# Splitting the second-phase butterfly and down-projection steps into smaller pieces at new schedule positions

A Trainium2 kernel in raw Bass, reviewed for correctness before it was run.

## The reference

~~~python
import numpy as np
import jax
import jax.numpy as jnp
def _softmax(x, axis=-1):
    return jax.nn.softmax(x, axis=axis)
def _gelu(x):
    return jax.nn.gelu(x, approximate=True)
def _silu(x):
    return jax.nn.silu(x)
def _sigmoid(x):
    return jax.nn.sigmoid(x)
def _layernorm(x, axis=-1, eps=1e-05):
    m = jnp.mean(x, axis=axis, keepdims=True)
    v = jnp.var(x, axis=axis, keepdims=True)
    return (x - m) / jnp.sqrt(v + eps)
def _scatter_add(tgt, idx, src, axis=0):
    return tgt.at[idx].add(src)
def _segment_sum(src, seg, n):
    return jax.ops.segment_sum(src, seg, n)
kernel_name = 'mk_flamingo_gated_d1_seqx_r4_4ce9b4'
def setup_inputs(seed: int=0):
    np.random.seed(seed)
    _w = jnp.asarray
    def _rec_inputs():
        import jax
        import jax.numpy as jnp
        _rk = jax.random.key(seed)
        x = -7.109e-05 + 0.9999 * jax.random.normal(jax.random.fold_in(_rk, 1), (4, 512, 512), jnp.float32)
        _lenS = 512 - jax.random.randint(jax.random.fold_in(_rk, 7), (4,), 0, max(1, 512 // 4) + 1, jnp.int32)
        _lenS2 = 512 - jax.random.randint(jax.random.fold_in(_rk, 8), (4,), 0, max(1, 512 // 4) + 1, jnp.int32)
        _ctx_2048P = jax.random.normal(jax.random.fold_in(_rk, 11), (4, 16, 512), jnp.float32)
        _ctx_2048c = jax.random.dirichlet(jax.random.fold_in(_rk, 511), 0.3 * jnp.ones((16,), jnp.float32), (4, 512))
        _ctx_2048t = jnp.einsum('bsk,bkd->bsd', _ctx_2048c, _ctx_2048P)
        _ctx_2048t = _ctx_2048t * jax.lax.rsqrt(jnp.mean(jnp.square(_ctx_2048t)) + 1e-12) * 0.953939
        ctx_2048 = -3.05549e-07 + 0.0199987 * (_ctx_2048t + 0.3 * jax.random.normal(jax.random.fold_in(_rk, 611), (4, 512, 512), jnp.float32))
        _g = jax.random.normal(jax.random.fold_in(_rk, 9001), (2, 1), jnp.float32)
        _g = jnp.sign(_g) * jnp.maximum(jnp.abs(_g), 1.0) + (_g == 0) * 1.0
        g_xattn = _g[0]
        g_ffn = _g[1]
        return (x, ctx_2048, g_xattn, g_ffn)
    x, ctx_2048, g_xattn, g_ffn = _rec_inputs()
    def _L0_xattn_setup():
        import jax, jax.numpy as jnp
        import numpy as np
        FP8_MAX = 448.0
        ACT_EPS = 0.0001
        W_EPS = 1e-06
        BLK = 128
        def quant_dequant_act_1x128(x):
            E, M, K = x.shape
            xb = x.reshape(E, M, K // BLK, BLK)
            amax = jnp.max(jnp.abs(xb), axis=-1, keepdims=True)
            safe = jnp.maximum(amax, ACT_EPS)
            q = (xb * (FP8_MAX / safe)).astype(jnp.float8_e4m3fn)
            return (q.astype(jnp.float32) * (safe / FP8_MAX)).reshape(E, M, K)
        def quant_dequant_weight_128x128(w):
            E, N, K = w.shape
            wb = w.reshape(E, N // BLK, BLK, K // BLK, BLK)
            amax = jnp.max(jnp.abs(wb), axis=(2, 4), keepdims=True)
            safe = jnp.maximum(amax, W_EPS)
            q = (wb * (FP8_MAX / safe)).astype(jnp.float8_e4m3fn)
            return (q.astype(jnp.float32) * (safe / FP8_MAX)).reshape(E, N, K)
        key = jax.random.key(seed)
        kx, kw = jax.random.split(key)
        E, M, K, N = (8, 1024, 512, 512)
        x = jax.random.normal(kx, (E, M, K), dtype=jnp.float32)
        weight = jax.random.normal(kw, (E, N, K), dtype=jnp.float32) * 0.02
        return {'x': x, 'weight': weight}
    _L0_xattn_all = _L0_xattn_setup()
    _L0_xattn_in = {k: v for k, v in _L0_xattn_all.items() if k in ()}
    del _L0_xattn_all
    def _L0_ffn_setup():
        import jax, jax.numpy as jnp
        import numpy as np
        EPS = 1e-05
        def fwht(x):
            orig_shape = x.shape
            n = orig_shape[-1]
            x = x.reshape(-1, n)
            h = 1
            while h < n:
                x = x.reshape(-1, n // (2 * h), 2, h)
                a, b = (x[:, :, 0, :], x[:, :, 1, :])
                x = jnp.stack([a + b, a - b], axis=2).reshape(-1, n)
                h *= 2
            return (x * (1.0 / np.sqrt(n))).reshape(orig_shape)
        def act_quant(x):
            scale = 127.0 / jnp.clip(jnp.max(jnp.abs(x), axis=-1, keepdims=True), EPS)
            q = jnp.clip(jnp.round(x * scale), -128.0, 127.0) / scale
            return x + jax.lax.stop_gradient(q - x)
        def weight_quant(w):
            scale = jnp.clip(jnp.mean(jnp.abs(w)), EPS)
            q = jnp.clip(jnp.round(w / scale), -1.0, 1.0) * scale
            return w + jax.lax.stop_gradient(q - w)
        def h_bitlinear(x, w):
            xq = act_quant(fwht(x))
            wq = weight_quant(w)
            return jnp.einsum('bsh,oh->bso', xq, wq)
        key = jax.random.key(seed)
        k1, k2, k3, k4 = jax.random.split(key, 4)
        H, I = (512, 2048)
        B, S = (2, 512)
        hidden_states = jax.random.normal(k1, (B, S, H), dtype=jnp.float32)
        w_gate = jax.random.normal(k2, (I, H), dtype=jnp.float32) * 0.02
        w_up = jax.random.normal(k3, (I, H), dtype=jnp.float32) * 0.02
        w_down = jax.random.normal(k4, (H, I), dtype=jnp.float32) * 0.02
        return {'hidden_states': hidden_states, 'w_gate': w_gate, 'w_up': w_up, 'w_down': w_down}
    _L0_ffn_all = _L0_ffn_setup()
    _L0_ffn_in = {k: v for k, v in _L0_ffn_all.items() if k in ('w_gate', 'w_up', 'w_down')}
    del _L0_ffn_all
    return {'x': x, 'ctx_2048': ctx_2048, 'g_xattn': g_xattn, 'g_ffn': g_ffn, 'L0_ffn_w_gate': _L0_ffn_in['w_gate'], 'L0_ffn_w_up': _L0_ffn_in['w_up'], 'L0_ffn_w_down': _L0_ffn_in['w_down']}
def reference(x, ctx_2048, g_xattn, g_ffn, L0_ffn_w_gate, L0_ffn_w_up, L0_ffn_w_down):
    import jax
    import jax.numpy as jnp
    def _L0_xattn_ref(x, weight):
        import jax, jax.numpy as jnp
        import numpy as np
        FP8_MAX = 448.0
        ACT_EPS = 0.0001
        W_EPS = 1e-06
        BLK = 128
        def quant_dequant_act_1x128(x):
            E, M, K = x.shape
            xb = x.reshape(E, M, K // BLK, BLK)
            amax = jnp.max(jnp.abs(xb), axis=-1, keepdims=True)
            safe = jnp.maximum(amax, ACT_EPS)
            q = (xb * (FP8_MAX / safe)).astype(jnp.float8_e4m3fn)
            return (q.astype(jnp.float32) * (safe / FP8_MAX)).reshape(E, M, K)
        def quant_dequant_weight_128x128(w):
            E, N, K = w.shape
            wb = w.reshape(E, N // BLK, BLK, K // BLK, BLK)
            amax = jnp.max(jnp.abs(wb), axis=(2, 4), keepdims=True)
            safe = jnp.maximum(amax, W_EPS)
            q = (wb * (FP8_MAX / safe)).astype(jnp.float8_e4m3fn)
            return (q.astype(jnp.float32) * (safe / FP8_MAX)).reshape(E, N, K)
        xq = quant_dequant_act_1x128(x)
        wq = quant_dequant_weight_128x128(weight)
        return jnp.einsum('emk,enk->emn', xq, wq)
    def _L0_ffn_ref(hidden_states, w_gate, w_up, w_down):
        import jax, jax.numpy as jnp
        import numpy as np
        EPS = 1e-05
        def fwht(x):
            orig_shape = x.shape
            n = orig_shape[-1]
            x = x.reshape(-1, n)
            h = 1
            while h < n:
                x = x.reshape(-1, n // (2 * h), 2, h)
                a, b = (x[:, :, 0, :], x[:, :, 1, :])
                x = jnp.stack([a + b, a - b], axis=2).reshape(-1, n)
                h *= 2
            return (x * (1.0 / np.sqrt(n))).reshape(orig_shape)
        def act_quant(x):
            scale = 127.0 / jnp.clip(jnp.max(jnp.abs(x), axis=-1, keepdims=True), EPS)
            q = jnp.clip(jnp.round(x * scale), -128.0, 127.0) / scale
            return x + jax.lax.stop_gradient(q - x)
        def weight_quant(w):
            scale = jnp.clip(jnp.mean(jnp.abs(w)), EPS)
            q = jnp.clip(jnp.round(w / scale), -1.0, 1.0) * scale
            return w + jax.lax.stop_gradient(q - w)
        def h_bitlinear(x, w):
            xq = act_quant(fwht(x))
            wq = weight_quant(w)
            return jnp.einsum('bsh,oh->bso', xq, wq)
        gate = h_bitlinear(hidden_states, w_gate)
        up = h_bitlinear(hidden_states, w_up)
        return h_bitlinear(jax.nn.silu(gate) * up, w_down)
    x = x + jnp.tanh(g_xattn[0]) * _L0_xattn_ref(_layernorm(x, axis=-1), ctx_2048)
    x = x + jnp.tanh(g_ffn[0]) * _L0_ffn_ref(_layernorm(x, axis=-1), L0_ffn_w_gate, L0_ffn_w_up, L0_ffn_w_down)
    return x
_drawn_inputs = setup_inputs
def setup_inputs(seed=0):
    import zlib
    import numpy as np
    out = dict(_drawn_inputs(seed))
    spreads = {}
    factors = {}
    for name, (base, spread) in spreads.items():
        noise = np.random.default_rng([zlib.crc32(name.encode()), seed]).standard_normal(out[name].shape)
        drawn = base * np.exp(spread * noise) if base else spread * noise
        out[name] = jnp.asarray(drawn.astype(out[name].dtype))
    for name, factor in factors.items():
        out[name] = (out[name] * factor).astype(out[name].dtype)
    return out
~~~

## The kernel before

This version passed the check below.

Parts that the change does not touch are left out, as marked.

~~~python
from contextlib import ExitStack
import concourse.bass as bass
from concourse import mybir
F32 = mybir.dt.float32
F32R = mybir.dt.float32r
BF16 = mybir.dt.bfloat16
I32 = mybir.dt.int32
ALU = mybir.AluOpType
ACT = mybir.ActivationFunctionType
AX_X = mybir.AxisListType.X
ROUND = 12582912.0
E4M3_ROUND = 1572864.0
E4M3_MIN = 2.0 ** -6
EXPONENT = 0x7F800000
def gated_cross_block(nc, x, ctx_in, g_xattn, g_ffn, w_gate, w_up, w_down, hadamard, identity, out):
    P = 128
    B, S, D = x.shape
    FF = w_gate.shape[0]
    NT = B * S // P
    TB = S // P
    KB = D // P
    OB = FF // P
    CH = 2 * P
    NC = B * S // CH
    HP = OB // 2
    NM = 3
    WG = OB * KB // 8
    ABS_PARTS = 4
    FREE = 2
    assert (P, TB, KB, OB) == (128, 4, 4, 16) and D == 512 and B == 4
    EPS_LN = 1e-5
    C1 = float(D) ** -0.5
# ... lines 33 to 39 left out
    with es:
        def sb(name, shape, dt=F32):
            return es.enter_context(nc.sbuf_tensor(name, shape, dt))
        def sem(name):
            return es.enter_context(nc.semaphore(name))
# ... lines 45 to 97 left out
        bank = [es.enter_context(nc.psum_tensor(f"bank{i}", [P, 512], F32)) for i in range(8)]
# ... lines 99 to 119 left out
        (gate_done, up_done, scaled_done, silu_done, a_done, hi_done, lo_done, had_done, ytmp_done, bit2_done,
         bit1a_done, bit1b_done, bit0_done, am2_done, tm2_done, rec2_done, sq2_done, s2_done, z_done, zq_done,
         trz_done, zqT_done, down_done, final_done) = [sem(n) for n in (
             "gate_done up_done scaled_done silu_done a_done hi_done lo_done had_done ytmp_done bit2_done "
             "bit1a_done bit1b_done bit0_done am2_done tm2_done rec2_done sq2_done s2_done z_done zq_done "
             "trz_done zqT_done down_done final_done").split()]
        settled = {e.engine: sem(f"settled_{k}") for k, e in (("pool", nc.gpsimd), ("act", nc.scalar), ("dve", nc.vector))}
        def ctx_live(b):
# ... lines 128 to 146 left out
        def unit(c, h, lag):
            u = HP * c + h - lag
            return None if isinstance(c, int) and not 0 <= u < HP * NC else (u, (h - lag) % 2)
        def tiles_at(c, pos, step):
            for i in range(2):
                lag = 1 + PLACES[step][i] // (2 * HP)
                if PLACES[step][i] % (2 * HP) == pos and not (isinstance(c, int) and not 0 <= c - lag < NC):
                    yield c - lag, 2 * (c - lag) + i, i, lag % 2
        def blocks(ap, k=KB):
# ... lines 156 to 160 left out
        def _(sp):
            def load_weights(m):
                for k in range(4):
                    need(sp, wz_done, ABS_PARTS * (m - 1) + k + 1)
                    if k == 3:
                        need(sp, wtr_done, m and FREE + WG * (m - 1) + 1)
                    part = w_v[m][:, k, :] if m == 2 else w_v[m][:, 4 * k:4 * k + 4, :]
                    sp.dma_start(raw[:, 2048 * k:2048 * (k + 1)], part).then_inc(w_loaded, 16)
            sp.dma_start(ctx_raw[:, :, :], ctx_v[0]).then_inc(ctx_loaded, 16)
            sp.dma_start(x_all[:, 0:TB, :], x_v[0]).then_inc(x_loaded, 16)
# ... lines 171 to 182 left out
            with sp.Fori(0, NT) as n:
                sp.wait_ge(final_done, FREE + n + 1)
                sp.dma_start(out_v[:, bass.ds(n, 1), :], x_all[:, bass.ds(n, 1), :]).then_inc(out_stored, 16)
            sp.wait_ge(out_stored, 16 * NT)
        @block.gpsimd
        def _(pool):
# ... lines 189 to 193 left out
            def round_up(n, q):
                pool.wait_ge(mg_done, n + 1)
                need(pool, tr1_done, n - 1)
                pool.tensor_tensor(t_r[:, q], v_r[:, q], xn_r[:, q], ALU.add).then_inc(t_done, 1)
            def butterflies(n, q):
                h, f = h2_r[:, q], bf_r[:, q]
                pool.wait_ge(h2_done, n + 1)
                need(pool, yqb_done, n - 1)
                pool.tensor_tensor(f[:, 0:256], h[:, 0:256], h[:, 256:512], ALU.add)
                pool.tensor_tensor(f[:, 256:512], h[:, 0:256], h[:, 256:512], ALU.subtract).then_inc(bfa_done, 1)
                pool.wait_ge(bfa_done, n + 1)
                h4 = h.rearrange("p (a c n) -> p a c n", a=2, c=2)
                f4 = f.rearrange("p (a c n) -> p a c n", a=2, c=2)
                pool.tensor_tensor(h4[:, :, 0], f4[:, :, 0], f4[:, :, 1], ALU.add)
                pool.tensor_tensor(h4[:, :, 1], f4[:, :, 0], f4[:, :, 1], ALU.subtract).then_inc(bfb_done, 1)
            def to_codes(n, q):
                pool.wait_ge(yq_done, FREE + n + 1)
                need(pool, trq_done, FREE + n)
                settle(pool)
                pool.tensor_scalar(yq_b[:, :], bf_r[:, q], 1.0, -ROUND, ALU.mult, ALU.add).then_inc(yqb_done, 1)
            def ctx_round_up(b, r):
                pool.wait_ge(cmg_done, TB * b + r + 1)
                pool.tensor_tensor(ctx_raw[:, r, :], ctx_raw[:, r, :], ctx_e[:, r % 2, :],
                                   ALU.add).then_inc(ct_done, 1)
            def w_codes(m, g):
                pool.wait_ge(wclamp_done, ABS_PARTS * m + g // 2 + 1)
                if g > 0:
                    pool.wait_ge(wcode_done, WG * m + g)
                else:
                    pool.wait_ge(wz_done, ABS_PARTS * m + ABS_PARTS)
                settle(pool)
                pool.tensor_scalar(codes_at(g), work[:, 1024 * g:1024 * (g + 1)], 1.0, -ROUND,
                                   ALU.mult, ALU.add).then_inc(wcode_done, 1)
            def phase1(b, weights, weights_last, ctx_next):
                for j in range(TB):
                    if j == 0 and ctx_live(b):
                        ctx_round_up(b, 1)
                    if t := tile(b, j, 2):
                        rsqrt(*t[:2], var2, rstd2, var2_done, rstd2_done, h2_done)
                    if t := tile(b, j, 0):
                        round_up(*t[:2])
                    if t := tile(b, j, -1):
                        rsqrt(*t[:2], var1, rstd1, var1_done, rstd1_done, xn_done)
                    if weights and j == 3:
                        w_codes(b, 0)
                        w_codes(b, 1)
                    if t := tile(b, j, 2):
                        butterflies(*t[:2])
                    if j == 0 and ctx_live(b):
                        ctx_round_up(b, 2)
                    if t := tile(b, j, 3):
                        to_codes(*t[:2])
                    if j == 0 and ctx_live(b):
                        ctx_round_up(b, 3)
                    if weights_last and j == 0:
                        w_codes(b - 1, 6)
                        w_codes(b - 1, 7)
                    if j == 3 and ctx_next:
                        ctx_round_up(b + 1, 0)
                    if weights and j == 3:
                        for g in range(2, 6):
                            w_codes(b, g)
            nc.gpsimd.memset(minus_half, -0.5).then_inc(power_made, 1)
            for count in (rot_done, yq_done, trq_done, xqT_done, wev_act, wev_dve, wtr_done, trz_done, zqT_done,
                          down_done, final_done):
                pool.nop().then_inc(count, FREE)
            pool.wait_ge(power_made, 1)
            rsqrt(0, 0, var1, rstd1, var1_done, rstd1_done, 0)
            ctx_round_up(0, 0)
            phase1(0, True, False, True)
            with pool.Fori(1, B - 1) as b:
                phase1(b, True, True, True)
            phase1(B - 1, False, True, False)
            phase1(B, False, False, False)
            def low_part(u, s):
                pool.wait_ge(hi_done, u + 1)
                need(pool, had_done, u - 1)
                pool.tensor_tensor(lo[:, s, :], abuf[:, s], hi[:, s, :].bitcast(F32), ALU.subtract).then_inc(lo_done, 1)
            def bit1_sums(n, i, par):
                y = y_par[par][:, i].rearrange("p (g c n) -> p g c n", g=4, c=2)
                z = zbuf[:, i].rearrange("p (g c n) -> p g c n", g=4, c=2)
                pool.wait_ge(bit2_done, 2 * (n - i) + 4)
                need(pool, zq_done, n - 1)
                pool.tensor_tensor(z[:, :, 0], y[:, :, 0], y[:, :, 1], ALU.add).then_inc(bit1a_done, 1)
            def z_codes(n, i):
                pool.wait_ge(z_done, n + 1)
                need(pool, trz_done, FREE + 2 * (n - 1))
                settle(pool)
                pool.tensor_scalar(zq[:, i], zbuf[:, i], 1.0, -ROUND, ALU.mult, ALU.add).then_inc(zq_done, 1)
            def chunk(c, par):
                for pos in range(2 * HP):
                    h = pos // 2
                    if pos % 2 == 1 and (t := unit(c, h, 1)):
                        low_part(*t)
                    for _, n, i, back in tiles_at(c, pos, "bit1 sums"):
                        bit1_sums(n, i, par ^ back)
                    for _, n, i, back in tiles_at(c, pos, "codes"):
                        z_codes(n, i)
            chunk(0, 0)
            chunk(1, 1)
            with pool.Fori(1, NC // 2) as e:
                chunk(2 * e, 0)
                chunk(2 * e + 1, 1)
            chunk(NC, 0)
            chunk(NC + 1, 1)
        @block.scalar
        def _(act):
            act.dma_start(g_in[0:1, 0:1], g_xattn.rearrange("(a n) -> a n", a=1)).then_inc(g_loaded, 16)
            act.dma_start(g_in[0:1, 1:2], g_ffn.rearrange("(a n) -> a n", a=1)).then_inc(g_loaded, 16)
            act.dma_start(ident[:, :], identity).then_inc(const_loaded, 16)
            act.dma_start(had[:, :], hadamard).then_inc(const_loaded, 16)
            act.wait_ge(gates_spread, 1)
            act.activation(tg, bank[7][:, 0:2], ACT.Tanh).then_inc(gates_made, 1)
            def dequant(n, q):
                act.wait_ge(q_done, n + 1)
                for k in range(KB):
                    last = act.activation(t_r[:, q, P * k:P * (k + 1)], v_r[:, q, P * k:P * (k + 1)], ACT.Copy,
                                          scale=dq4[q][:, k:k + 1])
                last.then_inc(xdq_done, 1)
            def keep_xT(n, q):
                act.wait_ge(tr1_done, n + 1)
                need(act, attn_done, n)
                act.activation(turned_x[:, :], bank[2][:, :], ACT.Copy).then_inc(xT_done, 1)
            def keep_h2T(n, q):
                act.wait_ge(tr2_done, n + 1)
                need(act, rot_done, FREE + n)
                act.activation(turned_h[:, :], bank[4][:, :], ACT.Copy).then_inc(h2T_done, 1)
            def quant(n, q):
                act.wait_ge(sq1_done, n + 1)
                act.activation(bf_r[:, q], bank[5][:, :], ACT.Copy, scale=sq1[q], bias=ROUND).then_inc(yq_done, 1)
            def keep_xqT(n, q):
                act.wait_ge(trq_done, FREE + n + 1)
                settle(act)
                act.activation(xqT[:, :, bass.ds(P * n, P)],
                               blocks(bank[6][:, 0:256].bitcast(BF16)), ACT.Copy).then_inc(xqT_done, 1)
            def keep_wT(b, r):
                act.wait_ge(ctr_done, TB * b + r + 1)
                need(act, attn_done, TB * b)
                codes = bank[7][:, 0:256].bitcast(BF16)
                for k in range(KB):
                    last = act.activation(wT[:, k, P * r:P * (r + 1)], codes[:, P * k:P * (k + 1)], ACT.Copy,
                                          scale=cdq[:, KB * r + k:KB * r + k + 1])
                last.then_inc(wT_act, 1)
            def w_abs(m, parts):
                act.wait_ge(w_loaded, 64 * m + 64)
                need(act, wtr_done, FREE + WG * m - 3)
                settle(act)
                for k in parts:
                    last = act.activation(work[:, 1024 * k:1024 * (k + 1)].bitcast(BF16),
                                          raw[:, 2048 * k:2048 * (k + 1)], ACT.Abs, accum_out=wpart[:, k:k + 1])
                last.then_inc(wabs_done, 1)
            def w_round(m, k):
                act.wait_ge(winv_done, m + 1)
# ... lines 347 to 402 left out
            def keep_ytmp(u, m, s):
                act.wait_ge(had_done, u + 1)
                need(act, bit2_done, m - 1)
                act.activation(ytmp[:, s], bank[4][:, :], ACT.Copy).then_inc(ytmp_done, 1)
            def z_round(n, i, par):
                act.wait_ge(sq2_done, n + 1)
                act.activation(zbuf[:, i], y_par[par][:, i], ACT.Copy, scale=sq2[i], bias=ROUND).then_inc(z_done, 1)
            def keep_zqT(n, i, g):
                act.wait_ge(trz_done, FREE + 2 * n + g + 1)
                need(act, down_done, FREE + n - 1)
                act.activation(zqT[:, i, 1024 * g:1024 * (g + 1)], bank[6][:, :].bitcast(BF16),
                               ACT.Copy).then_inc(zqT_done, 1)
            def chunk(c, par):
                for pos in range(2 * HP):
                    h = pos // 2
                    if pos % 2 == 0 and (t := unit(c, h, 0)):
                        silu(*t)
                    if pos % 2 == 1:
                        if t := unit(c, h, 1):
                            high_part(*t)
                        if h % 2 == 1 and (t := unit(c, h, 3)):
                            keep_ytmp(t[0], 4 * c + (h - 3) // 2, (h - 3) // 2 % 2)
                    for _, n, i, back in tiles_at(c, pos, "round"):
                        z_round(n, i, par ^ back)
                    for g in range(2):
                        for _, n, i, back in tiles_at(c, pos, f"keep {g}"):
                            keep_zqT(n, i, g)
            chunk(0, 0)
# ... lines 431 to 437 left out
        def _(dve):
# ... lines 439 to 455 left out
            def variance1(n, q):
                dve.wait_ge(mv1_done, n + 1)
                dve.tensor_scalar(var1[q], mv1[q][:, 1:2], EPS_LN, None, ALU.add).then_inc(var1_done, 1)
            def norm1(n, q):
                dve.wait_ge(rstd1_done, n + 1)
                need(dve, q_done, n - 1)
                dve.tensor_scalar(xn_r[:, q], xt(n), mv1[q][:, 0:1], rstd1[q], ALU.subtract,
                                  ALU.mult).then_inc(xn_done, 1)
            def block_max1(n, q):
# ... lines 465 to 489 left out
            def round_down(n, q):
                dve.wait_ge(t_done, n + 1)
                dve.tensor_tensor(v_r[:, q], t_r[:, q], xn_r[:, q], ALU.subtract).then_inc(q_done, 1)
            def first_sum(n, q):
                dve.wait_ge(attn_done, n + 1)
                dve.scalar_tensor_tensor(xt(n), bank[3][:, :], tg[:, 0:1], xt(n), ALU.mult, ALU.add).then_inc(x1_done, 1)
            def stats2(n, q):
                dve.wait_ge(x1_done, n + 1)
# ... lines 498 to 503 left out
            def variance2(n, q):
                dve.wait_ge(mv2_done, n + 1)
                dve.tensor_scalar(var2[q], mv2[q][:, 1:2], EPS_LN, None, ALU.add).then_inc(var2_done, 1)
            def norm2(n, q):
                dve.wait_ge(rstd2_done, n + 1)
                need(dve, tr2_done, n - 1)
                dve.tensor_scalar(h2_r[:, q], xt(n), mv2[q][:, 0:1], rstd2[q], ALU.subtract,
                                  ALU.mult).then_inc(h2_done, 1)
            def row_max(n, q):
# ... lines 513 to 557 left out
            def ctx_round_down(b, r):
                dve.wait_ge(ct_done, TB * b + r + 1)
                need(dve, ctr_done, TB * (b - 1) + r + 1)
                dve.tensor_tensor(ctx_codes[:, r, :], ctx_raw[:, r, :], ctx_e[:, r % 2, :],
                                  ALU.subtract).then_inc(cq_done, 1)
            def keep_wT(b, r):
                dve.wait_ge(ctr_done, TB * b + r + 1)
# ... lines 565 to 567 left out
            def w_total(m):
                dve.wait_ge(wabs_done, 3 * m + 3)
                dve.tensor_reduce(wtot, wpart, AX_X, ALU.add).then_inc(wtot_done, 1)
            def w_scale(m):
                col = wscale[:, m:m + 1] if isinstance(m, int) else wscale[:, bass.ds(m, 1)]
# ... lines 573 to 672 left out
            ctx_block_max(0)
            ctx_scales(0)
            ctx_quantise(0, 0)
            ctx_quantise(0, 1)
            phase1(0, True, False, True)
            with dve.Fori(1, B - 1) as b:
                phase1(b, True, True, True)
            phase1(B - 1, False, True, False)
            phase1(B, False, False, False)
            dve.tensor_scalar(kg, wscale[:, 0:1], C1 / 127.0, None, ALU.mult).then_inc(k_done, 1)
            dve.tensor_scalar(ku, wscale[:, 1:2], C1 * C2 / 127.0, None, ALU.mult).then_inc(k_done, 1)
            dve.tensor_scalar(kd, wscale[:, 2:3], tg[:, 1:2], 1.0 / 127.0, ALU.mult, ALU.mult).then_inc(k_done, 1)
            dve.wait_ge(k_done, 3)
            dve.tensor_scalar(s1g, m_all, kg, None, ALU.mult).then_inc(s1g_done, 1)
            dve.tensor_scalar(zs, m_all, ku, None, ALU.mult).then_inc(zs_done, 1)
            dve.wait_ge(s1g_done, 1)
            dve.wait_ge(zs_done, 1)
            dve.tensor_scalar(zs127, zs, 127.0, None, ALU.mult).then_inc(zs_done, 1)
            dve.wait_ge(trq_done, FREE + NT)
            for k in range(4):
                s = k % 2
                need(dve, s1b_spread, k - 1)
                for j in range(TB):
                    last = dve.tensor_scalar(ring[3 + s][:, 0, P * j:P * (j + 1)], ident[:, :],
                                             s1g[:, TB * k + j:TB * k + j + 1], None, ALU.mult)
                last.then_inc(diag_done, 1)
            def scale_gate(c, u, s):
                g = bank[s][:, :].rearrange("p (k n) -> p k n", k=2)
                sc = s1b[:, bass.ds(CH * c, CH)].unsqueeze(1).to_broadcast([P, 2, CH])
                dve.wait_ge(gate_done, u + 1)
                need(dve, a_done, u - 1)
                dve.tensor_tensor(tbuf[:, s].rearrange("p (k n) -> p k n", k=2), g, sc, ALU.mult).then_inc(scaled_done, 1)
            def times_up(u, s):
                dve.wait_ge(silu_done, u + 1)
                dve.wait_ge(up_done, u + 1)
                need(dve, lo_done, u - 1)
                dve.tensor_tensor(abuf[:, s], bank[2 + s][:, :], tbuf[:, s], ALU.mult).then_inc(a_done, 1)
            def bit2(c, m, s, k, par):
                y = y_par[par].rearrange("p i (h g n) -> p i h g n", h=2, g=8)
                odd = bank[5][:, :].rearrange("p (i h n) -> p i h n", i=2, h=2)
                even = ytmp[:, s].rearrange("p (i h n) -> p i h n", i=2, h=2)
                dve.wait_ge(had_done, 2 * m + 2)
                dve.wait_ge(ytmp_done, m + 1)
                if k == 0:
                    need(dve, z_done, 2 * (c - 1))
                dve.tensor_tensor(y[:, :, :, k, :], even, odd, ALU.add)
                dve.tensor_tensor(y[:, :, :, k + 4, :], even, odd, ALU.subtract).then_inc(bit2_done, 1)
            def bit1_differences(n, i, par):
                y = y_par[par][:, i].rearrange("p (g c n) -> p g c n", g=4, c=2)
                z = zbuf[:, i].rearrange("p (g c n) -> p g c n", g=4, c=2)
                dve.wait_ge(bit2_done, 2 * (n - i) + 4)
                need(dve, zq_done, n - 1)
                dve.tensor_tensor(z[:, :, 1], y[:, :, 0], y[:, :, 1], ALU.subtract).then_inc(bit1b_done, 1)
            def bit0(n, i, par):
                y = y_par[par][:, i].rearrange("p (g c n) -> p g c n", g=8, c=2)
                z = zbuf[:, i].rearrange("p (g c n) -> p g c n", g=8, c=2)
                dve.wait_ge(bit1a_done, n + 1)
                dve.wait_ge(bit1b_done, n + 1)
                dve.tensor_tensor(y[:, :, 0], z[:, :, 0], z[:, :, 1], ALU.add)
                dve.tensor_tensor(y[:, :, 1], z[:, :, 0], z[:, :, 1], ALU.subtract).then_inc(bit0_done, 1)
            def max2(n, i, par):
                dve.wait_ge(bit0_done, n + 1)
                dve.tensor_reduce(am2[i], y_par[par][:, i], AX_X, ALU.max,
                                  apply_absolute_value=True).then_inc(am2_done, 1)
            def bound2(n, i):
                dve.wait_ge(am2_done, n + 1)
                dve.tensor_scalar(tm2[i], am2[i], zs[:, bass.ds(n, 1)], 1e-5, ALU.mult, ALU.max).then_inc(tm2_done, 1)
            def inverse2(n, i):
                dve.wait_ge(tm2_done, n + 1)
                dve.reciprocal(rec2[i], tm2[i]).then_inc(rec2_done, 1)
                dve.tensor_scalar(s2f[i], tm2[i], kd, None, ALU.mult).then_inc(s2_done, 1)
            def scale2(n, i):
                dve.wait_ge(rec2_done, n + 1)
                dve.tensor_scalar(sq2[i], rec2[i], zs127[:, bass.ds(n, 1)], None, ALU.mult).then_inc(sq2_done, 1)
            def second_sum(n, i):
                dve.wait_ge(down_done, FREE + n + 1)
                dve.wait_ge(s2_done, n + 1)
                dve.scalar_tensor_tensor(xt(n), bank[7][:, :], s2f[i], xt(n), ALU.mult, ALU.add).then_inc(final_done, 1)
            def chunk(c, par):
                for pos in range(2 * HP):
                    h = pos // 2
                    if pos % 2 == 0:
                        if t := unit(c, h, 0):
                            scale_gate(c, *t)
                        if h % 2 == 0 and unit(c, h, 4):
                            bit2(c - (h < 4), 4 * c + h // 2 - 2, h // 2 % 2, ORDER[h - 4][0], par ^ (h < 4))
                    elif t := unit(c, h, 1):
                        times_up(*t)
                    for _, n, i, back in tiles_at(c, pos, "bit1 differences"):
                        bit1_differences(n, i, par ^ back)
                    for _, n, i, back in tiles_at(c, pos, "bit0"):
                        bit0(n, i, par ^ back)
                    for _, n, i, back in tiles_at(c, pos, "max"):
                        max2(n, i, par ^ back)
                    for k, step in enumerate((bound2, inverse2, scale2)):
                        for _, n, i, back in tiles_at(c, pos, f"scale {k}"):
                            step(n, i)
                    for _, n, i, back in tiles_at(c, pos, "sum"):
                        second_sum(n, i)
            dve.wait_ge(s1b_done, 4)
            dve.wait_ge(wtr_done, FREE + NM * WG)
            chunk(0, 0)
            chunk(1, 1)
            with dve.Fori(1, NC // 2) as e:
                chunk(2 * e, 0)
                chunk(2 * e + 1, 1)
            chunk(NC, 0)
            chunk(NC + 1, 1)
        @block.tensor
        def _(pe):
            pe.wait_ge(consts_made, 4)
            pe.wait_ge(g_loaded, 32)
            pe.matmul(bank[7][:, 0:2], ones[0:1, :], g_in[0:1, :], start=True, stop=True).then_inc(gates_spread, 1)
            pe.wait_ge(gates_made, 1)
            def transpose_x(n, q):
                pe.wait_ge(xdq_done, n + 1)
                need(pe, xT_done, n)
                for k in range(KB):
                    last = pe.transpose(bank[2][:, P * k:P * (k + 1)], t_r[:, q, P * k:P * (k + 1)], ident[:, :])
                last.then_inc(tr1_done, 1)
            def attend(n, q, b):
                pe.wait_ge(xT_done, n + 1)
                pe.wait_ge(wT_act, 2 * b + 2)
                pe.wait_ge(wT_dve, 2 * b + 2)
                need(pe, x1_done, n)
                for k in range(KB):
                    last = pe.matmul(bank[3][:, :], turned_x[:, P * k:P * (k + 1)], wT[:, k, :],
                                     start=(k == 0), stop=(k == KB - 1))
                last.then_inc(attn_done, 1)
            def transpose_h2(n, q):
                pe.wait_ge(bfb_done, n + 1)
                need(pe, h2T_done, n)
                for k in range(KB):
                    last = pe.transpose(bank[4][:, P * k:P * (k + 1)], h2_r[:, q, P * k:P * (k + 1)], ident[:, :])
                last.then_inc(tr2_done, 1)
            def rotate(n, q):
                pe.wait_ge(h2T_done, n + 1)
                need(pe, yq_done, FREE + n)
                for k in range(KB):
                    last = pe.matmul(bank[5][:, P * k:P * (k + 1)], turned_h[:, P * k:P * (k + 1)], had[:, :],
                                     start=True, stop=True)
                last.then_inc(rot_done, 1)
            def transpose_codes(n, q):
                pe.wait_ge(yqb_done, n + 1)
                need(pe, xqT_done, FREE + n)
                dst = bank[6][:, 0:256].bitcast(BF16)
                for k in range(KB):
                    last = pe.transpose(dst[:, P * k:P * (k + 1)], yq_b[:, P * k:P * (k + 1)], ident_b[:, :])
                last.then_inc(trq_done, 1)
            def ctx_max_transpose(b):
                pe.wait_ge(cam_done, b + 1)
# ... lines 824 to 828 left out
            def ctx_transpose(b, r):
# ... lines 830 to 839 left out
                for k in range(KB):
                    last = pe.transpose(codes[:, P * k:P * (k + 1)], ctx_codes[:, r, P * k:P * (k + 1)], ident_b[:, :])
                last.then_inc(ctr_done, 1)
            def w_spread(m):
                pe.wait_ge(wtot_done, m + 1)
# ... lines 845 to 847 left out
            def w_transpose(m, g):
# ... lines 849 to 858 left out
                for k in range(8):
                    last = pe.transpose(dst[:, P * k:P * (k + 1)], codes_at(g)[:, P * k:P * (k + 1)], ident_b[:, :])
                last.then_inc(wtr_done, 1)
            def phase1(b, weights, weights_last, ctx_next):
                for j in range(TB):
# ... lines 864 to 891 left out
                        w_transpose(b - 1, 5)
                    if weights_last and j == 1:
                        w_transpose(b - 1, 6)
                        w_transpose(b - 1, 7)
                    if weights and j == 3:
                        w_transpose(b, 0)
                        w_transpose(b, 1)
            ctx_max_transpose(0)
            ctx_spread(0)
            phase1(0, True, False, True)
            with pe.Fori(1, B - 1) as b:
                phase1(b, True, True, True)
            phase1(B - 1, False, True, False)
            phase1(B, False, False, False)
            pe.wait_ge(wev_act, FREE + WG // 2 * NM)
            pe.wait_ge(wev_dve, FREE + WG // 2 * NM)
            for k in range(4):
                pe.wait_ge(diag_done, k + 1)
                need(pe, s1b_done, k - 1)
                pe.matmul(bank[k % 2][:, :], ones[:, :], ring[3 + k % 2][:, 0, :], start=True,
                          stop=True).then_inc(s1b_spread, 1)
            pe.wait_ge(s1b_done, 4)
            pe.wait_ge(xqT_done, FREE + NT)
            def project(c, h, u, s, m, dst, done, used):
                need(pe, used, u - 1)
                for i in range(2):
                    ob = ORDER[h][i]
                    for k in range(KB):
                        last = pe.matmul(dst[:, CH * i:CH * (i + 1)],
                                         ternary[:, m, D * ob + P * k:D * ob + P * (k + 1)],
                                         xqT[:, k, bass.ds(CH * c, CH)], start=(k == 0), stop=(k == KB - 1))
                last.then_inc(done, 1)
            def transform(u, s, free_sem, free_count):
                pe.wait_ge(lo_done, u + 1)
                need(pe, free_sem, free_count)
                for i in range(2):
                    step = 0
                    for k in range(2):
                        for part in (hi, lo):
                            last = pe.matmul(bank[4 + s][:, CH * i:CH * (i + 1)],
                                             part[:, s, CH * k + P * i:CH * k + P * (i + 1)],
                                             had_r[:, P * k:P * k + CH], start=(step == 0), stop=(step == 3))
                            step += 1
                last.then_inc(had_done, 1)
            def transpose_z(n, i, g):
                pe.wait_ge(zq_done, n + 1)
                need(pe, zqT_done, FREE + 2 * n + g)
                dst = bank[6][:, :].bitcast(BF16)
                for k in range(8):
                    at = 1024 * g + P * k
                    last = pe.transpose(dst[:, P * k:P * (k + 1)], zq[:, i, at:at + P], ident_b[:, :])
                last.then_inc(trz_done, 1)
            wd = w_down_t.rearrange("p (h i n) -> p h i n", h=KB, i=OB)
            def down(n, i):
                pe.wait_ge(zqT_done, FREE + 2 * n + 2)
                need(pe, final_done, FREE + n)
                dst = bank[7][:, :].rearrange("p (h n) -> p h n", h=KB)
                for k in range(OB):
                    last = pe.matmul(dst, zqT[:, i, P * k:P * (k + 1)], wd[:, :, k, :], start=(k == 0),
                                     stop=(k == OB - 1))
                last.then_inc(down_done, 1)
            def chunk(c, par):
                for pos in range(2 * HP):
                    h = pos // 2
                    if pos % 2 == 0:
                        if t := unit(c, h, 0):
                            project(c, h, *t, 0, bank[h % 2], gate_done, scaled_done)
                            project(c, h, *t, 1, bank[2 + h % 2], up_done, a_done)
                    elif t := unit(c, h, 2):
                        if h % 2 == 0:
                            transform(*t, ytmp_done, 4 * c + (h - 2) // 2)
                        else:
                            transform(*t, bit2_done, 4 * c + (h - 3) // 2)
                    for g in range(2):
                        for _, n, i, back in tiles_at(c, pos, f"transpose {g}"):
                            transpose_z(n, i, g)
                    for _, n, i, back in tiles_at(c, pos, "down"):
                        down(n, i)
            chunk(0, 0)
            chunk(1, 1)
            with pe.Fori(1, NC // 2) as e:
                chunk(2 * e, 0)
                chunk(2 * e + 1, 1)
            chunk(NC, 0)
            chunk(NC + 1, 1)
ORDER = [(0, 8), (4, 12), (1, 9), (5, 13), (2, 10), (6, 14), (3, 11), (7, 15)]
PLACES = {
    "bit1 sums": (4, 12),
    "bit1 differences": (5, 13),
    "bit0": (7, 15),
    "max": (10, 18),
    "scale 0": (11, 19),
    "scale 1": (12, 20),
    "scale 2": (13, 21),
    "round": (13, 21),
    "codes": (15, 23),
    "transpose 0": (17, 25),
    "transpose 1": (18, 26),
    "keep 0": (17, 25),
    "keep 1": (18, 26),
    "down": (19, 27),
    "sum": (21, 29),
}
def kernel(x, ctx_2048, g_xattn, g_ffn, L0_ffn_w_gate, L0_ffn_w_up, L0_ffn_w_down):
    import numpy as np
    import concourse.bacc as bacc
    from concourse.bass_utils import run_bass_kernel_spmd
    h = np.ones((1, 1), np.float32)
    while h.shape[0] < 128:
        h = np.block([[h, h], [h, -h]])
    arrays = {
        "x": x, "ctx_2048": ctx_2048, "g_xattn": g_xattn, "g_ffn": g_ffn, "w_gate": L0_ffn_w_gate,
        "w_up": L0_ffn_w_up, "w_down": L0_ffn_w_down, "hadamard": h, "identity": np.eye(128, dtype=np.float32),
    }
    arrays = {f"{k}_dram": np.ascontiguousarray(a) for k, a in arrays.items()}
    nc = bacc.Bacc("TRN2", target_bir_lowering=False, num_devices=1)
    args = [nc.dram_tensor(k, a.shape, mybir.dt.from_np(a.dtype), kind="ExternalInput").ap()
            for k, a in arrays.items()]
    out = nc.dram_tensor("out_dram", x.shape, F32, kind="ExternalOutput").ap()
    gated_cross_block(nc, *args, out)
    r = run_bass_kernel_spmd(nc, [arrays], core_ids=[0])
    return r.results[0]["out_dram"]
~~~

## The change

The second phase runs a software pipeline of 16 positions per chunk, with `PLACES` saying at which position each engine handles each token tile. The change cuts three long steps into shorter ones: the GpSimd bit-1 sums become two halves, the VectorE bit-0 butterfly becomes an add step and a subtract step, and the 16-matmul down projection becomes four groups of four. The pieces sit at successive positions, so the per-unit work of the gate, up and transform path is held up less by one long instruction or burst. The semaphore counts and the position of the final sum move to match.

~~~diff
--- before.py
+++ after.py
@@ -268,14 +268,15 @@
             def low_part(u, s):
                 pool.wait_ge(hi_done, u + 1)
                 need(pool, had_done, u - 1)
                 pool.tensor_tensor(lo[:, s, :], abuf[:, s], hi[:, s, :].bitcast(F32), ALU.subtract).then_inc(lo_done, 1)
-            def bit1_sums(n, i, par):
+            def bit1_sums(n, i, par, half):
+                part = slice(2 * half, 2 * half + 2)
                 y = y_par[par][:, i].rearrange("p (g c n) -> p g c n", g=4, c=2)
                 z = zbuf[:, i].rearrange("p (g c n) -> p g c n", g=4, c=2)
                 pool.wait_ge(bit2_done, 2 * (n - i) + 4)
                 need(pool, zq_done, n - 1)
-                pool.tensor_tensor(z[:, :, 0], y[:, :, 0], y[:, :, 1], ALU.add).then_inc(bit1a_done, 1)
+                pool.tensor_tensor(z[:, part, 0], y[:, part, 0], y[:, part, 1], ALU.add).then_inc(bit1a_done, 1)
             def z_codes(n, i):
                 pool.wait_ge(z_done, n + 1)
                 need(pool, trz_done, FREE + 2 * (n - 1))
                 settle(pool)
@@ -284,10 +285,11 @@
                 for pos in range(2 * HP):
                     h = pos // 2
                     if pos % 2 == 1 and (t := unit(c, h, 1)):
                         low_part(*t)
-                    for _, n, i, back in tiles_at(c, pos, "bit1 sums"):
-                        bit1_sums(n, i, par ^ back)
+                    for half in range(2):
+                        for _, n, i, back in tiles_at(c, pos, f"bit1 sums {half}"):
+                            bit1_sums(n, i, par ^ back, half)
                     for _, n, i, back in tiles_at(c, pos, "codes"):
                         z_codes(n, i)
             chunk(0, 0)
             chunk(1, 1)
@@ -722,17 +724,17 @@
                 z = zbuf[:, i].rearrange("p (g c n) -> p g c n", g=4, c=2)
                 dve.wait_ge(bit2_done, 2 * (n - i) + 4)
                 need(dve, zq_done, n - 1)
                 dve.tensor_tensor(z[:, :, 1], y[:, :, 0], y[:, :, 1], ALU.subtract).then_inc(bit1b_done, 1)
-            def bit0(n, i, par):
+            def bit0(n, i, par, sign):
                 y = y_par[par][:, i].rearrange("p (g c n) -> p g c n", g=8, c=2)
                 z = zbuf[:, i].rearrange("p (g c n) -> p g c n", g=8, c=2)
-                dve.wait_ge(bit1a_done, n + 1)
+                dve.wait_ge(bit1a_done, 2 * n + 2)
                 dve.wait_ge(bit1b_done, n + 1)
-                dve.tensor_tensor(y[:, :, 0], z[:, :, 0], z[:, :, 1], ALU.add)
-                dve.tensor_tensor(y[:, :, 1], z[:, :, 0], z[:, :, 1], ALU.subtract).then_inc(bit0_done, 1)
+                dve.tensor_tensor(y[:, :, sign], z[:, :, 0], z[:, :, 1],
+                                  (ALU.add, ALU.subtract)[sign]).then_inc(bit0_done, 1)
             def max2(n, i, par):
-                dve.wait_ge(bit0_done, n + 1)
+                dve.wait_ge(bit0_done, 2 * n + 2)
                 dve.tensor_reduce(am2[i], y_par[par][:, i], AX_X, ALU.max,
                                   apply_absolute_value=True).then_inc(am2_done, 1)
             def bound2(n, i):
                 dve.wait_ge(am2_done, n + 1)
@@ -759,10 +761,11 @@
                     elif t := unit(c, h, 1):
                         times_up(*t)
                     for _, n, i, back in tiles_at(c, pos, "bit1 differences"):
                         bit1_differences(n, i, par ^ back)
-                    for _, n, i, back in tiles_at(c, pos, "bit0"):
-                        bit0(n, i, par ^ back)
+                    for sign in range(2):
+                        for _, n, i, back in tiles_at(c, pos, f"bit0 {sign}"):
+                            bit0(n, i, par ^ back, sign)
                     for _, n, i, back in tiles_at(c, pos, "max"):
                         max2(n, i, par ^ back)
                     for k, step in enumerate((bound2, inverse2, scale2)):
                         for _, n, i, back in tiles_at(c, pos, f"scale {k}"):
@@ -941,16 +944,18 @@
                     at = 1024 * g + P * k
                     last = pe.transpose(dst[:, P * k:P * (k + 1)], zq[:, i, at:at + P], ident_b[:, :])
                 last.then_inc(trz_done, 1)
             wd = w_down_t.rearrange("p (h i n) -> p h i n", h=KB, i=OB)
-            def down(n, i):
-                pe.wait_ge(zqT_done, FREE + 2 * n + 2)
-                need(pe, final_done, FREE + n)
+            def down(n, i, part):
+                pe.wait_ge(zqT_done, FREE + 2 * n + 1 + part // 2)
+                if part == 0:
+                    need(pe, final_done, FREE + n)
                 dst = bank[7][:, :].rearrange("p (h n) -> p h n", h=KB)
-                for k in range(OB):
+                for k in range(OB // 4 * part, OB // 4 * (part + 1)):
                     last = pe.matmul(dst, zqT[:, i, P * k:P * (k + 1)], wd[:, :, k, :], start=(k == 0),
                                      stop=(k == OB - 1))
-                last.then_inc(down_done, 1)
+                if part == 3:
+                    last.then_inc(down_done, 1)
             def chunk(c, par):
                 for pos in range(2 * HP):
                     h = pos // 2
                     if pos % 2 == 0:
@@ -964,10 +969,11 @@
                             transform(*t, bit2_done, 4 * c + (h - 3) // 2)
                     for g in range(2):
                         for _, n, i, back in tiles_at(c, pos, f"transpose {g}"):
                             transpose_z(n, i, g)
-                    for _, n, i, back in tiles_at(c, pos, "down"):
-                        down(n, i)
+                    for part in range(4):
+                        for _, n, i, back in tiles_at(c, pos, f"down {part}"):
+                            down(n, i, part)
             chunk(0, 0)
             chunk(1, 1)
             with pe.Fori(1, NC // 2) as e:
                 chunk(2 * e, 0)
@@ -975,11 +981,13 @@
             chunk(NC, 0)
             chunk(NC + 1, 1)
 ORDER = [(0, 8), (4, 12), (1, 9), (5, 13), (2, 10), (6, 14), (3, 11), (7, 15)]
 PLACES = {
-    "bit1 sums": (4, 12),
+    "bit1 sums 0": (4, 12),
+    "bit1 sums 1": (5, 13),
     "bit1 differences": (5, 13),
-    "bit0": (7, 15),
+    "bit0 0": (7, 15),
+    "bit0 1": (8, 16),
     "max": (10, 18),
     "scale 0": (11, 19),
     "scale 1": (12, 20),
     "scale 2": (13, 21),
@@ -988,10 +996,13 @@
     "transpose 0": (17, 25),
     "transpose 1": (18, 26),
     "keep 0": (17, 25),
     "keep 1": (18, 26),
-    "down": (19, 27),
-    "sum": (21, 29),
+    "down 0": (19, 27),
+    "down 1": (20, 28),
+    "down 2": (21, 29),
+    "down 3": (22, 30),
+    "sum": (23, 31),
 }
 def kernel(x, ctx_2048, g_xattn, g_ffn, L0_ffn_w_gate, L0_ffn_w_up, L0_ffn_w_down):
     import numpy as np
     import concourse.bacc as bacc
~~~

## The check

The check is the build for the chip, then a run in the instruction-level simulator with its race detector on. The run must end, and the outputs must be finite and agree with the reference within bounds. The ways it can end:

A. it passes
B. a data race: two accesses to the same memory (SBUF, PSUM or DRAM) that nothing orders, a PSUM bank conflict among them
C. a semaphore race: a wait that different increments can meet, or an increment or clear that is not ordered with a wait and can change what the wait sees
D. deadlock or hang: instructions wait on each other for ever, whether the build finds the cycle, the simulator stops, or the run times out
E. NaN or inf turns up in an output or on the way
F. wrong values: finite, but they differ from the reference by more than the check allows
G. a read of memory that was never written or still holds another tile's data, or an access out of bounds
H. the build refuses the kernel: no space, an operand or instruction that the hardware rules do not allow, or a check of the builder such as low-precision accumulation
I. the chip stops the program with an error

## The review, before the run

**Accumulation in `bank[7]`, the least trusted place.** One group now spans four positions, 3 to 6 for i=0 and 11 to 14 for i=1.
- `start=(k == 0)` falls only in part 0 and `stop=(k == OB - 1)` only in part 3. The ranges 0-3, 4-7, 8-11 and 12-15 cover all 16 blocks in the old order.
- Between the parts PE writes only banks 0-3 (`project`) and 4-5 (`transform`). `transpose_z` writes bank 6 at positions 1, 2, 9 and 10. The Trainium skill's PSUM page confines the clearing of written-bits to the bank being written, so the partial sum survives.
- Two tiles never interleave, since 6 comes before 11 and 14 before position 3 of the next chunk.
- Part 0 alone waits for `final_done`, `FREE + n`. Later parts follow it on the same queue, so the DVE read of tile n-1 is ordered before all four.

**`zqT`.** `keep_zqT` raises the count to FREE+2n+1 after half 0 and FREE+2n+2 after half 1.
- Parts 0 and 1 read columns 0-1023 and wait for FREE+2n+1. Parts 2 and 3 read 1024-2047 and wait for FREE+2n+2. `part // 2` is right.
- Reuse by tile n+2 waits for `down_done` at FREE+n+1, and that count is raised only after part 3.

**`bit1a_done`.** There are two increments per tile, all from GpSimd, in the order (n, half 0), (n, half 1), (n+1, half 0), at places 4, 5, 12 and 13. `bit0` waits for 2n+2, so both halves have read `y` and written `z` before `y` is overwritten. `z[:, part, 0]` with slices 0:2 and 2:4 covers the four groups, disjoint from the DVE writes to `z[:, :, 1]`.

**`bit0_done`.** There are two increments per tile in tile order: positions 7, 8, 15, then 0 of the next chunk. `max2` waits for 2n+2, so it sees both signs. Neither `bit0` piece changes `z`, so the second still reads intact inputs. `z_round` overwrites `zbuf` only after `sq2_done`, which follows `max2`.

**Place 16.** The second sign of tile i=1 is the only new piece that crosses a chunk boundary.
- Lag is 2, position 0, `back` is 0, so `par ^ 0` picks the parity of chunk c-2, as it must. For i=0 the lag is 1 and the parity flips.
- At position 0 `bit2` writes the other parity buffer, that of chunk c-1.
- `y_par[c%2]` is first refilled at position 8, behind `need(dve, z_done, 2 * (c - 1))`, which covers tile 2(c-2)+1.

**`zbuf` reuse.** Both halves keep `need(pool, zq_done, n - 1)`, which covers tile n-2, the last user of slot i.

**Trip counts.** Every place is below 32, so no lag exceeds 2. Chunk 9 handles tiles 14 and 15 last, with `sum` at positions 7 and 15. Chunks 0 and 1 drop negative tiles, and the loop starts at chunk 2, where c-2 is 0. Final counts: 32 `bit1a_done`, 32 `bit0_done`, FREE+16 `down_done`, FREE+16 `final_done`.

**Small scalars.** `s2f[i]` is read by the sum at 23 or 31 and rewritten by `inverse2` of tile n+2 at 28 or 36, behind its wait for `tm2_done`, which `bound2` of that tile raises on DVE after the sum. `sq2`, `am2` and `tm2` keep their old order.

**Deadlock.**
- The sum at position 7 needs PE position 6. Part 0 at position 11 needs DVE position 7. Part 0 at position 3 needs DVE position 15 of the previous chunk, which needs PE position 14 there.
- Half 1 of the sums now follows `low_part` at positions 5 and 13. That waits for ACT and DVE `times_up` at the same position, issued before DVE reaches `bit0` at 7 or 15.
- `keep 0` of the next chunk comes after part 3 of the tile it displaces.
- Every dependency points backwards in the schedule.

**Build and numerics.** All new `PLACES` keys match the strings used, and no visible caller uses an old key. Shapes [P,2,256] and [P,8,128] agree across operands, and dtypes are unchanged. Arithmetic and accumulation order are identical to the passing version.

Chances: A 93%, B 2%, C 1%, D 1%, E 0.5%, F 1%, G 0.5%, H 0.5%, I 0.5%.
Forecast: A.

## The result

The version passed the check.

## Why

The change cuts work without altering arithmetic or operand order. It held because every count, wait and read range that depended on the old size was changed with it, or already covered the new pieces.

**One accumulation over four positions.** `down` keeps `start=(k == 0)` and `stop=(k == OB - 1)` on the global index. With OB = 16 the parts run 0-3, 4-7, 8-11 and 12-15, so exactly one matmul starts the group and one ends it. Between the parts PE writes other banks, and `bank[7]` keeps its partial sum. On a chip, using a part-local index for `start` would have discarded the earlier sums at each part and given wrong values.

**`bank[7]` against the VectorE read.** Part 0 alone has `need(pe, final_done, FREE + n)`. The other parts follow it on the PE queue, so one wait guards all four. `down_done` rises only under `if part == 3:`. With an increment in every part, the waits of `second_sum` and `keep_zqT` could have been met before the group they stand for was finished.

**`zqT` halves.** Parts 0 and 1 read columns 0-1023, and parts 2 and 3 read 1024-2047. `keep_zqT` counts one per half, so `FREE + 2 * n + 1 + part // 2` names the half being read. Dropping the `+ 1` would have let part 0 read before the first half was copied.

**Doubled counts.** `bit1a_done` and `bit0_done` now rise twice per tile, in tile order, from one engine each. Both waits became `2 * n + 2`. A `bit1a_done` wait left at `n + 1` would have been met for tile 15 by 16 increments, which is tile 7's work. A `bit0_done` wait left behind would no longer have covered both signs, and it counts although writer and reader share VectorE. The Trainium skill's VectorE page says that two consecutive VectorE operations with no semaphore between them do not make a read after a write safe; it measured one operation in between as enough to remove the stale read, and except for the last two tiles other VectorE work does stand between these two.

**Intact inputs for the second sign.** The first `bit0` piece writes only `y[:, :, 0]`, and both pieces read only `z`. ScalarE overwrites `zbuf` after `sq2_done`, which is behind `max2`, which needs both signs.

**The chunk boundary.** Place 16 gives lag 1 + 16 // 16 = 2 and position 0. `back` is then 0, and the parity is that of chunk c-2. The first sign, at place 15, has lag 1 and a flipped parity. At position 0 `bit2` writes the buffer of chunk c-1, the other one. The buffer of chunk c-2 is refilled at position 8, behind `need(dve, z_done, 2 * (c - 1))`. A place of 32 or more would have given a lag of at least 3, and the two trailing chunks after the last full one would not have reached it for the last tiles. The largest place is 31.

**Moving the sum.** `second_sum` went from 21 and 29 to 23 and 31, one position after part 3. Its scalar `s2f[i]` is rewritten by `inverse2` two tiles later, at 28 and 36 on the same scale, behind a wait for `tm2_done`, which `bound2` of that later tile raises on VectorE after the sum. Left at 21, the sum for the first tile would have stood at position 5 on VectorE, before part 3 at position 6 on PE. Whether that would stall or block was not run.

The pass covers this build, one run and its race detector. It does not show whether the split made the kernel faster, and no version with a slip above was run. The bodies of `need`, `settle` and `high_part` are left out, so the steps through them rest on the pass.

## On a chip

The pass says nothing of time, and no chip run is shown. By the places in the code, the second half of the GpSimd sums for a tile stands at the same position as VectorE's `bit1_differences`. The Trainium skill's SBUF page says that a VectorE instruction with two SBUF inputs and a GpSimd instruction that reads SBUF exclude each other, so the gain from the split has to be measured.

## The review in hindsight

The forecast was right. The deciding step was to treat each split as a change of counting: two `bit1a_done` and two `bit0_done` per tile against waits of `2 * n + 2`, but still one `down_done` per tile, raised after part 3.

The second useful step was to single out place 16 as the only new piece that crosses a chunk boundary, and to work out its lag, parity and the next writer of that buffer. Listing which banks PE writes between the parts closed the doubt about the open accumulation.

One step is thinner than it reads. The deadlock paragraph says that `low_part` waits for "ACT and DVE `times_up` at the same position", but the body of `high_part` is left out above. That link was inferred from the names and the visible waits, and it would have been better marked so.

## What to carry to other kernels

When one instruction or burst is split into pieces, decide for each semaphore whether it counts pieces or whole tiles, then recompute every wait on it, same-engine waits included. When an accumulation is spread over time, list what the same engine writes between the pieces and which other engines touch that bank, keep the start flag on the global index and raise the completion on the last piece only. In a schedule table, work out lag, position and buffer parity for any entry that crosses a boundary, and check that the trailing trips still reach the last entry.
